# A change to a kernel

A Trainium2 kernel in raw Bass for eight cores. Each change is traced through the code before it is run; then its result is given, and at the end why.

## The inputs

From the reference program:

~~~python
kernel_name = 'mk_conv_seq_d2_conv_nhwc256_r4_4aea4e'
~~~

The reference program's inputs, by name, type and shape, before any split over the cores:

~~~text
x: float32 [32, 56, 56, 64]
L0_conv_kernel: float32 [3, 3, 64]
L1_conv_afno_w1: float32 [2, 16, 4, 32]
L1_conv_afno_b1: float32 [2, 16, 32]
L1_conv_afno_w2: float32 [2, 16, 32, 4]
L1_conv_afno_b2: float32 [2, 16, 4]
L1_conv_wq: float32 [64, 64]
L1_conv_bq: float32 [64]
L1_conv_wk: float32 [64, 64]
L1_conv_bk: float32 [64]
L1_conv_wv: float32 [64, 64]
L1_conv_bv: float32 [64]
L1_conv_lnk_g: float32 [8, 8]
L1_conv_lnk_b: float32 [8, 8]
L1_conv_lnv_g: float32 [8, 8]
L1_conv_lnv_b: float32 [8, 8]
L1_conv_wo: float32 [64, 64]
L1_conv_bo: float32 [64]
L1_conv_w_up: float32 [512, 64]
L1_conv_b_up: float32 [512]
L1_conv_w_down: float32 [64, 512]
L1_conv_b_down: float32 [64]
L1_conv_n1_g: float32 [64]
L1_conv_n1_b: float32 [64]
L1_conv_n2_g: float32 [64]
L1_conv_n2_b: float32 [64]
L1_conv_n3_g: float32 [64]
L1_conv_n3_b: float32 [64]
~~~

## The kernel

This version passes the check below. Parts that the changes do not touch are left out, as marked.

~~~python
from contextlib import ExitStack
import numpy as np
import concourse.bass as bass
import concourse.mybir as mybir
F32 = mybir.dt.float32
I32 = mybir.dt.int32
ALU = mybir.AluOpType
ACT = mybir.ActivationFunctionType
AX_X = mybir.AxisListType.X
B, H, W, C = 32, 56, 56, 64
CORES = 8
BC = B // CORES
PAIRS = BC // 2
TOK = H * W
KW = W // 2 + 1
FREQ = KW * H
NB, EXP, HEADS = 16, 8, 8
BS, DH = C // NB, C // HEADS
HID = BS * EXP
RELU_DVE = [(1, 3, 5, 7)] * 8
FF = C * EXP
EPS, LAM = 1e-5, 0.01
P = 128
BANK = 512
T2 = 2 * W
NT = H // 2
CH = 8 * W
NCH = TOK // CH
# ... lines 29 to 34 left out
CHUNK_OF = [2 * (j % ROW_TILES) + j // ROW_TILES for j in range(HC)]
ST_BANKS = [(len(STEPS) * HC + g) % 6 for g in range(6)] + [6, 7]
UC = FF // P
KV_JOBS = NT // 2
KV_AHEAD, KV_LAG = 6, 6
LN1_FROM = NCH - 2
# ... lines 41 to 55 left out
NEXT_BANKS = (5, 6)
NEXT_DVE = NCH - 2
# ... lines 58 to 60 left out
ZW = KW * 2
DW = 2 * ZW
KP = (KW + 1) // 2
HS = 64
# ... lines 65 to 101 left out
        k_centre=centre, k_centre_head=np.eye(P) - same_head / DH,
# ... lines 103 to 125 left out
        rows = slice(n * BS, (n + 1) * BS)
# ... lines 127 to 162 left out
        at, parts = 0, []
# ... lines 164 to 171 left out
def build(nc, x, out, groups, places):
    ctx = ExitStack()
    with ctx:
        def sb(name, shape, dt=F32):
            return ctx.enter_context(nc.sbuf_tensor(name, shape, dt))
        stored = ctx.enter_context(nc.semaphore("stored"))
        sems = []
        def sem(name):
            s = ctx.enter_context(nc.semaphore(name))
            sems.append(s)
            return s
# ... lines 183 to 187 left out
        wt = {n: group_sb[group][0:shape[0], at:at + shape[1]] for n, (group, at, shape) in places.items()}
        eye = wt["k_eye"]
        v_fix, v_first, wo_c, rest_g, k_sel, v_sel, o_sel = (big[:, used + n * P:used + (n + 1) * P] for n in range(7))
        kv_c = big[:, used + 7 * P:used + 9 * P]
        l1_w = sb("l1_w", [P, 2 * P])
        up_w = sb("up_w", [P, FF])
        col = {n: wt["w_cols"][:, i:i + 1] for i, n in enumerate(
            ["n1_g", "n1_b", "n2_g", "n2_b", "n3_g", "n3_b", "bq", "bk", "bv", "bo", "lnv_g", "lnv_b", "b_down"])}
        kv_w = sb("kv_w", [P, 2 * P])
        wo_v, wq_g, gc = sb("wo_v", [P, P]), sb("wq_g", [P, P]), sb("gc", [P, P])
        cb0, qb = sb("cb0", [P, 1]), sb("qb", [P, 1])
        y_b = sb("y_b", [P, 1])
        kvb_col = sb("kvb_col", [P, 2])
        up_b = sb("up_b", [P, UC])
# ... lines 202 to 208 stand in the diff
        tk = sb("tk", [P, 2 * KP * P])
        tk_tile = tk[:, :].rearrange("p (t c) -> p t c", c=P)
        tk_part = tk[:, :].rearrange("p (k r c) -> p k r c", k=KP, c=P)
        parts = sb("parts", [P, 4 * FREQ])
# ... lines 213 to 227 left out
        sx = sb("sx", [P, 2 * KW * HS])
# ... lines 229 to 232 left out
        ln_sum, ln_std, ln_rstd = (sb("ln_" + n, [P, NT * 2]) for n in ("sum", "std", "rstd"))
        kv_sum, kv_std = (sb("kv_" + n, [P, 2, BANK // DH]) for n in ("sum", "std"))
        tap_p = sb("tap_p", [P, (NCH - NEXT_DVE) * CH])
        kv_rstd = sb("kv_rstd", [P, 4, BANK // DH])
        eps, gelu_ready = sb("eps", [P, 1]), sb("gelu_ready", [P, 1])
        ln_half, ln_prod = sb("ln_half", [P, NT * 2]), sb("ln_prod", [P, NT * 2])
        kv_masked, kvt = sb("kv_masked", [P, P]), sb("kvt", [P, P])
# ... lines 240 to 253 stand in the diff
            sem(n) for n in ("dw_mm", "dw_out", "dc_in", "zw_ready", "zt_mm", "zt_act", "zt_dve", "dh_mm", "f_act", "f_dve"))
        v_dve, v_pool = sem("v_dve"), sem("v_pool")
        m_in = [sem(f"m_in{n}") for n in range(len(QUARTERS))]
        l1_mm, relu_act, relu_dve, l2_mm, over_out, spec_out = (
# ... lines 258 to 265 stand in the diff
            sem(n) for n in ("kvt_ready", "kv_chain", "t1_mm", "t1_out", "mix_mm", "mix_ready"))
        x4_mm, x4_kept, ln3_sq, ln3_sum, ln3_guess, ln3_rstd, ln3_out = (
            sem(n) for n in ("x4_mm", "x4_kept", "ln3_sq", "ln3_sum", "ln3_guess", "ln3_rstd", "ln3_out"))
        ut_mm, u_act, u_dve, up_mm, gelu_out, down_mm, res_out, o_out = (
            sem(n) for n in ("ut_mm", "u_act", "u_dve", "up_mm", "gelu_out", "down_mm", "res_out", "o_out"))
        all_sems = range(sems[0].num, sems[-1].num + 1)
        assert len(all_sems) == len(sems)
        def bank(b, n, parts=P):
            return ps[0:parts, b, 0:n]
# ... lines 275 to 291 left out
        def norm_values(eng, t, done):
            src, by = head_tiles(t, 1)
# ... lines 294 to 344 left out
        def tap_regions(conv, i, row, n):
            (r0, r1, c0, c1), src = tap_area(taps_from(row)[i], row, n)
            to, image = (a[:, :].rearrange("p (h w) -> p h w", w=W)[:, r0:r1, c0:c1] for a in (conv, xin))
            assert i or (r0, r1, c0, c1) == (row, row + n, 0, W)
            return to, to if i else image, src
# ... lines 350 to 355 left out
        def conv_tap(dve, conv, i, row, n):
            to, before, src = tap_regions(conv, i, row, n)
            dve.scalar_tensor_tensor(to, src, tap_weight(i, row), before, ALU.mult, ALU.add).then_inc(conv_done, 1)
# ... lines 359 to 361 left out
        def deviations(act, first, last, done):
            at = slice(first * 8, last * 8)
            act.activation(ln_std[0:T2, at], ln_sum[0:T2, at], ACT.Sqrt, bias=eps[0:T2, :]).then_inc(done, 1)
        def inverses(dve, first, last, done):
            at = slice(first * 8, last * 8)
            dve.reciprocal(ln_rstd[0:T2, at], ln_std[0:T2, at]).then_inc(done, 1)
        def ln1_product(pe, x1_next, g):
            if g == 0:
                pe.wait_ge(conv_done, len(TAPS))
            if g < 2:
                pe.wait_ge(o_out, LN1_FROM - 1)
            if g == NEXT_DVE:
                pe.wait_ge(conv_pool, len(TAPS))
            if g >= 2:
                pe.wait_ge(ln1_out, g - 1)
            for s in range(4):
                t = 4 * g + s
                mm = pe.matmul(ps[0:T2, NEXT_BANKS[g % 2], s * P:(s + 1) * P], x1_next[:, t * T2:(t + 1) * T2],
                               wt["k_centre"][:, :], start=True, stop=True)
            mm.then_inc(ln1_mm, 1)
        def ln1_square(act, g):
            act.wait_ge(ln1_mm, g + 1)
            if g >= 2:
                act.wait_ge(ln1_sum, g - 1)
            act.activation(sq[0:T2, g % 2, :], bank(NEXT_BANKS[g % 2], BANK, T2), ACT.Square, scale=C ** -0.5)\
# ... lines 387 to 398 stand in the diff
            pe.wait_ge(x_norm, g + 1)
            if g >= 5:
                pe.wait_ge(dw_out, g - 4)
            for s in range(4):
                mm = pe.matmul(ps[:, DW_BANKS[g % 5], s * DW:(s + 1) * DW], tk_tile[0:T2, 4 * g + s, :],
                               wt["k_dft_w"][:, :], start=True, stop=True)
            mm.then_inc(dw_mm, 1)
        def row_transform_copy(act, g):
            act.wait_ge(dw_mm, g + 1)
            act.activation(zw[:, :, 8 * g:8 * g + 8, :].rearrange("p k h r -> p h k r"),
                           bank(DW_BANKS[g % 5], 4 * DW).rearrange("p (h k r) -> p h k r", h=8, r=2), ACT.Copy,
                           scale=col["n1_g"]).then_inc(dw_out, 1)
        X_PARTS = ((47, 9, low_in), (15, 32, mid_in), (0, 15, top_in))
        DVE_ROWS = ((48, 8), (0, 16))
# ... lines 413 to 418 stand in the diff
            @block.sync
            def _(sp):
                sp.dma_start(group_sb["first"][:, :], groups["first"]).then_inc(first_in, 16)
                for row, n, arrived in X_PARTS:
                    at = slice(row * W, (row + n) * W)
                    sp.dma_start(xin[:, at], x[0, :, at]).then_inc(arrived, 16)
# ... lines 425 to 437 stand in the diff
                pool.memset(vhat[:, :, :, :], 1.0)
                pool.memset(khat[:, :, :, :], 1.0)
                pool.memset(spec[:, :, :, H:HS], 0.0)
                pool.wait_ge(second_in, 16)
                pool.tensor_tensor(y_b[:, :], col["b_down"], col["n3_b"], ALU.add)
                pool.tensor_scalar(dc_b[:, :], col["n1_b"], float(np.sqrt(W)), None, ALU.mult)
                pool.tensor_scalar(dc_s[:, :], col["n1_b"], float(np.sqrt(TOK)), None, ALU.mult)
                pool.wait_ge(kept_in, 16)
# ... lines 446 to 450 left out
            def _(pe):
                def conv_taps(which):
                    for t in which:
                        for c in range(4):
                            row = 8 * (PE_BLOCK + c)
                            if t < 0:
                                area = (row, row + 8, 0, W)
                                src = xin[:, :].rearrange("p (h w) -> p h w", w=W)[:, row:row + 8, :]
                            else:
                                area, src = tap_area(t, row, 8)
                            r0, r1, c0, c1 = (area[0] - row, area[1] - row, area[2], area[3])
                            for r in range(4):
                                lanes = slice(32 * r, 32 * r + 32)
                                to = ps[32 * c:32 * c + 32, r, 0:CH].rearrange("p (h w) -> p h w", w=W)[:, r0:r1, c0:c1]
# ... lines 465 to 468 left out
                def centre_tiled():
                    pe.wait_ge(prep_in, 16)
                    pe.wait_ge(conv_act, 4)
                    for s in range(4):
                        for r in range(4):
                            for c in range(4):
# ... lines 475 to 477 left out
                                if s == r == 3:
                                    mm.then_inc(ln1_mm, 1)
                def centre(i):
                    pe.wait_ge(second_in, 16)
# ... lines 482 to 492 stand in the diff
                    mm.then_inc(dw_mm, 1)
                def weight_products():
                    pe.wait_ge(prep_in, 16)
                    pe.matmul(ps[:, PREP_BANK, 0:P], wt["w_wk"][:, :], wt["k_centre_head"][:, :], start=True, stop=True)
                    pe.matmul(ps[:, PREP_BANK, P:2 * P], wt["w_wv"][:, :], wt["k_centre_head"][:, :], start=True, stop=True)
                    pe.matmul(ps[:, PREP_BANK, 2 * P:3 * P], wt["w_wo"][:, :], wt["k_centre"][:, :], start=True, stop=True)
                    for n, name in enumerate(("w_wkT", "w_wvT", "w_wqT")):
                        pe.matmul(ps[:, PREP_BANK, 3 * P + n:3 * P + n + 1], wt[name][:, :], col["n2_b"], start=True, stop=True)
                    for u in range(UC):
                        mm = pe.matmul(ps[:, PREP_BANK, 3 * P + 3 + u:3 * P + 4 + u], wt["w_up"][:, u * P:(u + 1) * P],
# ... lines 503 to 508 stand in the diff
                    pe.matmul(ps[:, FOLD_BANK, 0:P], k_sel[:, :], wt["k_centre_head"][:, :], start=False, stop=False)
                    pe.matmul(ps[:, FOLD_BANK, P:2 * P], v_sel[:, :], wt["k_centre_head"][:, :], start=False, stop=True)
                    pe.matmul(ps[:, FOLD_BANK, 2 * P:3 * P], rest_g[:, :], wt["k_centre"][:, :], start=True, stop=False)
# ... lines 512 to 518 stand in the diff
                pe.wait_ge(low_in, 16)
                conv_taps(range(-1, 5))
                centre(0)
                conv_taps(range(5, len(TAPS)))
                centre(1)
# ... lines 524 to 534 stand in the diff
                act.activation(ln_std[:, 0:1], eps[:, :], ACT.Sqrt)
                def conv_copy(r):
                    act.wait_ge(conv_mm, 1)
                    act.activation(conv_place(r), bank(r, CH), ACT.Copy).then_inc(conv_act, 1)
                def square(i):
                    act.wait_ge(ln1_mm, i + 1)
                    if i >= 2:
# ... lines 542 to 547 stand in the diff
                def spectrum_copy(i):
                    act.wait_ge(dw_mm, i + 1)
                    h = 8 * LN1_ORDER[i]
                    act.activation(zw[:, :, h:h + 8, :].rearrange("p k h r -> p h k r"),
                                   bank(LN1_BANKS[i], 4 * DW).rearrange("p (h k r) -> p h k r", h=8, r=2), ACT.Copy,
                                   scale=col["n1_g"]).then_inc(dw_out, 1)
                def layer1_sign(oi):
                    dst, src = (a[:, :].rearrange("p (c o m) -> p c o m", o=2, m=C)[:, :, oi, :] for a in (l1_w, wt["w_l1"]))
                    act.wait_ge(prep_in, 16)
# ... lines 557 to 559 left out
                def layer2_sign():
                    act.wait_ge(kept_in, 16)
                    minus = wt["w_l2"][64:128, :].rearrange("p (c o m) -> p c o m", o=2, m=16)[:, :, 0, :]
                    act.activation(minus, minus, ACT.Copy, scale=-1.0)
                def weight_scales():
                    act.wait_ge(prep_in, 16)
                    act.activation(rest_g[:, :], wt["k_image_rest"][:, :], ACT.Copy, scale=col["n2_g"])
                    act.activation(v_fix[:, :], wt["k_head_rest"][:, :], ACT.Copy, scale=col["lnv_g"])
# ... lines 568 to 597 stand in the diff
                up_scale()
# ... lines 599 to 629 stand in the diff
                    dve.wait_ge(ln1_sq, i + 1)
                    squares_sum(dve, LN1_ORDER[i], sq[0:T2, i % 2, :], ln1_sum)
                def norm(i):
                    blk = LN1_ORDER[i]
                    dve.wait_ge(ln1_std, i + 1)
                    inverses(dve, blk, blk + 1, ln1_rstd)
                    dve.wait_ge(ln1_rstd, i + 1)
                    dve.tensor_tensor(tk[0:T2, blk * BANK:(blk + 1) * BANK].rearrange("p (n c) -> p n c", c=C),
# ... lines 638 to 643 stand in the diff
                                  wt["k_eye32"].unsqueeze(1).broadcast_to([P, len(TAPS), 32]),
                                  wt["w_conv"].unsqueeze(2).broadcast_to([P, len(TAPS), 32]), ALU.mult).then_inc(diag_out, 1)
                dve.wait_ge(low_in, 16)
                for i, (row, n) in enumerate(DVE_ROWS):
                    for t in range(len(TAPS)):
                        if i and not t:
                            dve.wait_ge(mid_in, 16)
# ... lines 651 to 657 stand in the diff
                sums(2)
                norm(1)
                norm(2)
                sums(3)
                sums(4)
                norm(3)
                sums(5)
                norm(4)
# ... lines 666 to 678 stand in the diff
            with nc.Block() as block:
                @block.sync
                def _(sp):
                    if not final:
                        sp.dma_start(xin[:, :], x[pair + 1, :, :]).then_inc(x_in, 16)
                    for n in range(len(QUARTERS)):
                        sp.wait_ge(f_act, n + 1)
                        sp.wait_ge(f_dve, n + 1)
                        for b in range(2):
                            for ri in range(2):
                                sp.dma_start(*moved(b, ri, quarter(n))).then_inc(m_in[n], 16)
                    for c, n in STORES:
                        at = slice(c * CH, (c + n) * CH)
                        sp.wait_ge(o_out, c + n)
                        sp.dma_start(out[pair, :, at], ostage[:, at]).then_inc(stored, 16)
                @block.tensor
                def _(pe):
# ... lines 696 to 734 left out
                    def spectrum_transposes(g):
# ... lines 736 to 742 left out
                        for k in st_pairs(g):
                            n = pair_rows(k)
                            for b in range(2):
                                o, at = ((k % 2) * 2 + b) * P, (b * KW + 2 * k) * HS
# ... lines 747 to 761 left out
                    for part in range(4):
# ... lines 763 to 765 left out
                        for i in range(4):
                            for ri, name in enumerate(("k_idft_re", "k_idft_im")):
                                for odd in range(2):
                                    k = 8 * part + 2 * i + odd
                                    if k < KW:
                                        rows = slice(odd * HS, odd * HS + H)
                                        mm = pe.matmul(ps[:, ST_BANKS[2 * part + odd], i * T2:(i + 1) * T2],
                                                       tk_part[rows, k // 2, ri, :], wt[name][rows, :],
                                                       start=(ri == 0), stop=(ri == 1))
                                        if ri == 1 and k in last:
                                            mm.then_inc(ih_mm, 1)
                    pe.wait_ge(v_out, 8)
# ... lines 778 to 784 stand in the diff
                        if t >= 6:
                            pe.wait_ge(kc_out, t - 5)
                        for s in range(2):
                            at = (2 * t + s) * T2
                            mm = pe.matmul(ps[0:T2, t % 6, s * 2 * P:(s + 1) * 2 * P], x3[:, at:at + T2],
                                           kv_w[:, :], start=True, stop=True)
                        mm.then_inc(kv_mm, 1)
                    def keep_busy(n):
                        for _ in range(n):
                            pe.matmul(bank(7, 2 * P), wt["k_centre"][:, :], wt["w_down"][:, 0:2 * P], start=True, stop=True)
                    def kv_products(t):
                        pe.wait_ge(k_hat, t + 1)
                        wait_values(pe, t)
                        for s in range(2):
# ... lines 799 to 829 stand in the diff
                        if t >= KV_LAG:
                            kv_products(t - KV_LAG)
                        if t >= KV_JOBS:
# ... lines 833 to 835 left out
                    pe.matmul(bank(0, P), kvt[:, :], wo_v[:, :], start=True, stop=True).then_inc(t1_mm, 1)
                    keep_busy(1)
                    pe.wait_ge(t1_out, 1)
                    pe.matmul(bank(1, P), wq_g[:, :], t1[:, :], start=True, stop=True).then_inc(mix_mm, 1)
# ... lines 840 to 901 left out
                    for c in range(whole_chunks(final)[-1] + 1, NCH):
                        for half in range(2):
# ... lines 904 to 906 left out
                            if half == 0 and c + 1 < NCH:
                                u_transposes(c + 1)
                            if (c, half) == (LN1_FROM, 0) and not final:
# ... lines 910 to 916 stand in the diff
                    for u in range(UC):
                        down(NCH - 1, u)
                    if not final:
                        pe.wait_ge(gelu_out, NCH * 2 * UC)
                        pe.wait_ge(o_out, LN1_FROM)
# ... lines 922 to 924 left out
                def _(act):
                    for g in range(0, 8, 2):
                        first, n = KW_JOBS[g]
                        act.wait_ge(zt_mm, g + 1)
                        act.activation(tk_tile[0:T2, first:first + n, :],
                                       bank(g, n * P, T2).rearrange("p (k c) -> p k c", c=P), ACT.Copy).then_inc(zt_act, 1)
                    for g in range(0, 8, 2):
# ... lines 932 to 934 left out
                        act.activation(*frequencies(g), ACT.Copy).then_inc(f_act, 1)
                    def hidden(step, half):
                        cols = QUARTERS[STEPS[step][0]][1] * H
                        wait_hid_slot(act, step, half)
                        for c in range(half * ROW_TILES, (half + 1) * ROW_TILES):
                            if c not in RELU_DVE[step]:
                                job = step * HC + c
                                act.wait_ge(l1_mm, job + 1)
                                act.activation(f_hid[:, step % 2, c, 0:cols], bank(job % 6, cols), ACT.Relu,
                                               bias=wt["b_l1"][:, CHUNK_OF[c]:CHUNK_OF[c] + 1]).then_inc(relu_act, 1)
# ... lines 945 to 951 left out
                    def spectrum_copies(g):
                        act.wait_ge(st_mm, g + 1)
                        for k in st_pairs(g):
                            cp = act.activation(*st_copy(k), ACT.Copy)
# ... lines 956 to 965 left out
                    for g in range(0, NT // 4, 2):
                        act.wait_ge(vt_mm, g + 1)
                        act.activation(tk[0:DW, g * BANK:(g + 1) * BANK], bank(g, BANK, DW), ACT.Copy).then_inc(vt_act, 1)
                    def kv_square(t):
                        act.wait_ge(kv_mm, t + 1)
                        if t >= 4:
                            act.wait_ge(kv_summed, t - 3)
                        act.activation(kv_sq[0:T2, t % 4, :], bank(t % 6, BANK, T2), ACT.Square, scale=DH ** -0.5)\
                            .then_inc(kv_sqd, 1)
                    def kv_copy(t):
                        if t >= 6:
                            act.wait_ge(k_hat, t - 5)
                            wait_values(act, t - 6)
                        act.activation(kc[0:T2, t % 6, :], bank(t % 6, BANK, T2), ACT.Copy).then_inc(kc_out, 1)
                    def kv_deviation(t):
                        act.wait_ge(kv_summed, t + 1)
                        if t >= 2:
# ... lines 983 to 1006 stand in the diff
                        kv_deviation(t)
                        if t + 2 < KV_JOBS:
                            kv_copy(t + 2)
                    def ln3_square(g):
                        act.wait_ge(x4_mm, g + 1)
                        act.activation(x4_sq[0:T2, g, :], bank(g, BANK, T2), ACT.Square, scale=C ** -0.5).then_inc(ln3_sq, 1)
                    def x4_copy(g):
                        act.activation(tk[0:T2, g * BANK:(g + 1) * BANK], bank(g, BANK, T2), ACT.Copy).then_inc(x4_kept, 1)
                    def u_copy(c):
                        act.wait_ge(ut_mm, c + 1)
                        wait_u_slot(act, c)
                        act.activation(u_sb[:, c % U_SLOTS, :], bank(XT_BANK, CH), ACT.Copy).then_inc(u_act, 1)
# ... lines 1019 to 1025 left out
                    for c in range(NCH):
                        if c == 1:
                            act.wait_ge(ln3_sum, NT // 4)
                        if c >= 2:
                            act.wait_ge(down_mm, c - 1)
                        for j in range(2 * UC):
                            job = c * 2 * UC + j
                            act.wait_ge(up_mm, job + 1)
                            act.activation(m_hid[:, c % 2, j, :], bank(banks[job], CH), ACT.Gelu,
                                           bias=up_b[:, j // 2:j // 2 + 1]).then_inc(gelu_out, 1)
# ... lines 1036 to 1044 left out
                def _(dve):
# ... lines 1046 to 1090 left out
                    for part in range(4):
                        for i, (_, ks, held) in enumerate(inverse_banks(part)):
                            at = slice(ks[0], ks[-1] + 1, 2)
                            rows = vw[:, :, at, :].rearrange("p h k r -> p k h r")
                            dve.wait_ge(ih_mm, 2 * part + i + 1)
                            dve.tensor_tensor(rows, bank(held, len(ks) * T2).rearrange("p (k h r) -> p k h r", h=H, r=2),
                                              zw[:, at, :, :], ALU.add).then_inc(v_out, 1)
                    for g in range(1, NT // 4, 2):
                        dve.wait_ge(vt_mm, g + 1)
                        dve.tensor_copy(tk[0:DW, g * BANK:(g + 1) * BANK], bank(g, BANK, DW)).then_inc(vt_dve, 1)
                    def kv_squares_sum(t):
                        dve.wait_ge(kv_sqd, t + 1)
                        if t >= 2:
                            dve.wait_ge(kv_stdd, t - 1)
                        dve.tensor_reduce(kv_sum[0:T2, t % 2, :],
                                          kv_sq[0:T2, t % 4, :].rearrange("p (n c) -> p n c", c=DH), AX_X, ALU.add)\
                           .then_inc(kv_summed, 1)
# ... lines 1108 to 1112 left out
                        dve.reciprocal(kv_rstd[0:T2, t % 4, :], kv_std[0:T2, t % 2, :]).then_inc(kv_rstdd, 1)
                    def values(t):
                        dve.wait_ge(kv_rstdd, t + 1)
                        dve.wait_ge(kc_out, t + 1)
# ... lines 1117 to 1133 stand in the diff
                            dve.tensor_tensor(
                                tk[0:T2, g * BANK:(g + 1) * BANK].rearrange("p (n c) -> p n c", c=C)[:, :, 1:],
# ... lines 1136 to 1143 stand in the diff
                        if t <= KV_JOBS:
                            kv_inverse(t - 1)
                        if t >= 2 and t - 2 in VALUES_DVE:
                            values(t - 2)
                    dve.wait_ge(kv_acc, KV_JOBS)
                    dve.tensor_tensor(kv_masked[:, :], bank(6, P), gk[:, :], ALU.mult).then_inc(kv_chain, 1)
                    dve.wait_ge(kv_chain, 1)
                    dve.scalar_tensor_tensor(kvt[:, :], bk[:, :], ps[:, 6, P:P + 1], kv_masked[:, :],
                                             ALU.mult, ALU.add).then_inc(kvt_ready, 1)
                    dve.wait_ge(t1_mm, 1)
                    dve.tensor_copy(t1[:, :], bank(0, P)).then_inc(t1_out, 1)
                    dve.wait_ge(mix_mm, 1)
                    dve.tensor_tensor(mix[:, :], bank(1, P), gc[:, :], ALU.add).then_inc(mix_ready, 1)
# ... lines 1157 to 1159 left out
                    def ln3_inverses(batch):
                        first, last = LN3_BATCHES[batch]
                        at = slice(first * 8, last * 8)
# ... lines 1163 to 1191 left out
                    def output(c):
                        at = slice(c * CH, (c + 1) * CH)
                        dve.wait_ge(down_mm, c + 1)
                        dve.wait_ge(res_out, c + 1)
                        dve.tensor_tensor(ostage[:, at], bank(down_banks[c], CH), ostage[:, at], ALU.add).then_inc(o_out, 1)
# ... lines 1197 to 1208 left out
                    for c in range(NCH):
                        if U_ACT < c + 1 < NCH and (final or c not in whole_chunks(final)):
                            u_copy(c + 1)
                        if not final:
                            for t in range(taps_done, taps_done + NEXT_TAPS[c]):
                                if t == 0:
# ... lines 1215 to 1221 stand in the diff
                        if c >= 1 and (final or c < LN1_FROM):
                            output(c - 1)
                        if not final:
                            for u in range(UC):
# ... lines 1226 to 1236 left out
                @block.gpsimd
                def _(pool):
                    if not final:
# ... lines 1240 to 1246 stand in the diff
                            pool.tensor_scalar(product, src, tap_weight(t, rows[0]), None, ALU.mult).then_inc(tap_out, 1)
                            pool.wait_ge(tap_out, t + 1)
                            pool.tensor_tensor(to, before, product, ALU.add).then_inc(conv_pool, 1)
                    for t in range(NT // 4):
                        pool.wait_ge(iw_mm, t + 1)
                        pool.memset(tk[0:T2, t * BANK:(t + 1) * BANK].rearrange("p (n c) -> p n c", c=C)[:, :, 0:1], 1.0)\
                            .then_inc(ones_out, 1)
                    for t in range(KV_JOBS):
# ... lines 1255 to 1258 left out
                        src, by = head_tiles(t, 0)
                        pool.tensor_tensor(khat[0:T2, t % 3, :, 0:P].rearrange("p s (h d) -> p s h d", d=DH), src,
                                           by.broadcast_to([T2, 2, P // DH, DH]), ALU.mult).then_inc(k_hat, 1)
                        if t not in VALUES_DVE:
                            norm_values(pool, t, v_pool)
                    def residual(c):
                        if c == 0 and pair > 0:
                            pool.wait_ge(stored, 16 * len(STORES) * pair)
# ... lines 1267 to 1291 left out
~~~

## The check

Each version is built for the chip and then run in the instruction-level simulator with its race detector on. The run must end, and the outputs must be finite and agree with the reference within bounds. A version can fail by a data race, a semaphore race, a deadlock, NaN or inf, wrong values, a read of memory that it has not written, or a refusal by the build. The simulator fills memory that was never written with NaN and refuses most reads of bytes that still belong to an earlier tile. The race detector takes semaphore waits and drains, with what follows from them, as order. Queue order serves between TensorE's matmuls and transposes, except in the row-tile case below; on another engine it does not order a compute instruction's write after an earlier compute instruction's read, whatever the distance. It also counts as data races, when nothing orders them, two engines on one PSUM bank and 32-partition quadrant, reads included; two matmuls from different row tiles of one tiling mode into one bank and quadrant; and two Pool instructions in which different Q7 cores both read or both write the same 16 partitions, the cores being counted from each operand's start partition. A wait on an engine's compute instruction covers its earlier compute instructions. Most reads of SBUF or PSUM bytes last written under another tensor's name are refused, padding included.

## Change 1, to the kernel above

~~~diff
--- before.py
+++ after.py
@@ -202,7 +202,8 @@
         shrink_lo, over_b = sb("shrink_lo", [P, 1]), sb("over_b", [P, 1])
         dc_b, dc_s = sb("dc_b", [P, 1]), sb("dc_s", [P, 1])
         xin = sb("xin", [P, TOK])
-        x1_of = [sb(f"x1_{pair}", [P, TOK]) for pair in range(PAIRS)]
+        x1 = sb("x1", [P, TOK])
+        c1 = sb("c1", [P, NT * P])
         flat = sb("flat", [P, H * ZW])
         zw = flat[:, :].rearrange("p (k h r) -> p k h r", h=H, r=2)
         x3 = flat[:, 0:TOK]
@@ -240,14 +241,15 @@
         t1 = sb("t1", [P, P])
         mix = sb("mix", [P, P])
         ps = ctx.enter_context(nc.psum_tensor("ps", [P, 8, BANK], F32))
-        first_in, second_in, mid_in, top_in, low_in, prep_in, kept_in, x1_in = (
-            sem(n) for n in ("first_in", "second_in", "mid_in", "top_in", "low_in", "prep_in", "kept_in", "x1_in"))
+        first_in, second_in, mid_in, top_in, low_in, prep_in, kept_in = (
+            sem(n) for n in ("first_in", "second_in", "mid_in", "top_in", "low_in", "prep_in", "kept_in"))
         diag_out, conv_mm, conv_act, tap_out, conv_pool = (
             sem(n) for n in ("diag_out", "conv_mm", "conv_act", "tap_out", "conv_pool"))
         eps_set, w_mm, w_act, w_sel, w_sign, w_fold_mm = (
             sem(n) for n in ("eps_set", "w_mm", "w_act", "w_sel", "w_sign", "w_fold_mm"))
         ones_out = sem("ones_out")
         x_in, conv_done = sem("x_in"), sem("conv_done")
+        x_kept, w_cols_out, fold_out = (sem(n) for n in ("x_kept", "w_cols_out", "fold_out"))
         ln1_mm, ln1_out, ln1_sq, ln1_sum, ln1_std, ln1_rstd, x_norm = (
             sem(n) for n in ("ln1_mm", "ln1_out", "ln1_sq", "ln1_sum", "ln1_std", "ln1_rstd", "x_norm"))
         dw_mm, dw_out, dc_in, zw_ready, zt_mm, zt_act, zt_dve, dh_mm, f_act, f_dve = (
@@ -258,8 +260,8 @@
             sem(n) for n in ("l1_mm", "relu_act", "relu_dve", "l2_mm", "over_out", "spec_out"))
         st_mm, st_act, st_dve, ih_mm, v_out, vt_mm, vt_act, vt_dve, iw_mm, x2_out = (
             sem(n) for n in ("st_mm", "st_act", "st_dve", "ih_mm", "v_out", "vt_mm", "vt_act", "vt_dve", "iw_mm", "x2_out"))
-        ln2_mm, ln2_sq, ln2_sum, ln2_std, ln2_rstd, ln2_out, x3_mm, x3_out = (
-            sem(n) for n in ("ln2_mm", "ln2_sq", "ln2_sum", "ln2_std", "ln2_rstd", "ln2_out", "x3_mm", "x3_out"))
+        ln2_sq, ln2_sum, ln2_std, ln2_rstd, ln2_out, x3_mm, x3_out = (
+            sem(n) for n in ("ln2_sq", "ln2_sum", "ln2_std", "ln2_rstd", "ln2_out", "x3_mm", "x3_out"))
         kv_mm, kc_out, kv_sqd, kv_summed, kv_stdd, kv_rstdd, k_hat, kv_acc = (
             sem(n) for n in ("kv_mm", "kc_out", "kv_sqd", "kv_summed", "kv_stdd", "kv_rstdd", "k_hat", "kv_acc"))
         kvt_ready, kv_chain, t1_mm, t1_out, mix_mm, mix_ready = (
@@ -387,12 +389,12 @@
                 .then_inc(ln1_sq, 1)
         def ln1_squares_sum(dve, g):
             dve.wait_ge(ln1_sq, g + 1)
-            dve.tensor_copy(tk[0:T2, g * BANK:(g + 1) * BANK], bank(NEXT_BANKS[g % 2], BANK, T2)).then_inc(ln1_out, 1)
+            dve.tensor_copy(c1[0:T2, g * BANK:(g + 1) * BANK], bank(NEXT_BANKS[g % 2], BANK, T2)).then_inc(ln1_out, 1)
             squares_sum(dve, g, sq[0:T2, g % 2, :], ln1_sum)
         def ln1_norm(dve, g):
-            tiles = tk[0:T2, g * BANK:(g + 1) * BANK].rearrange("p (n c) -> p n c", c=C)
+            tiles, kept = (a[0:T2, g * BANK:(g + 1) * BANK].rearrange("p (n c) -> p n c", c=C) for a in (tk, c1))
             dve.wait_ge(ln1_out, g + 1)
-            dve.tensor_tensor(tiles, tiles, ln_rstd[0:T2, g * 8:(g + 1) * 8].unsqueeze(2).broadcast_to([T2, 8, C]),
+            dve.tensor_tensor(tiles, kept, ln_rstd[0:T2, g * 8:(g + 1) * 8].unsqueeze(2).broadcast_to([T2, 8, C]),
                               ALU.mult).then_inc(x_norm, 1)
         DW_BANKS = (2, 3, 4, 7, 5)
         def row_transform(pe, g):
@@ -413,6 +415,7 @@
         PE_BLOCK = 2
         LN1_ORDER, LN1_BANKS = (6, 0, 1, 2, 3, 4, 5), (4, 5, 6, 0, 1, 2, 3)
         PREP_BANK, FOLD_BANK = 7, 4
+        KV_BIASES = 7
         def conv_place(r):
             return parts[:, r * CH:(r + 1) * CH]
         with nc.Block() as block:
@@ -425,13 +428,6 @@
                 sp.dma_start(group_sb["second"][:, :], groups["second"]).then_inc(second_in, 16)
                 sp.dma_start(group_sb["prep"][:, :], groups["prep"]).then_inc(prep_in, 16)
                 sp.dma_start(group_sb["kept"][:, :], groups["kept"]).then_inc(kept_in, 16)
-                for r in range(4):
-                    sp.wait_ge(conv_act, r + 1)
-                    for c in range(4):
-                        at = slice((PE_BLOCK + c) * CH, (PE_BLOCK + c + 1) * CH)
-                        sp.dma_start(x1_of[0][32 * r:32 * r + 32, at], conv_place(r)[32 * c:32 * c + 32, :])\
-                          .then_inc(x1_in, 16)
-                sp.wait_ge(x1_in, 256)
             @block.gpsimd
             def _(pool):
                 pool.memset(eps[:, :], EPS).then_inc(eps_set, 1)
@@ -482,11 +478,12 @@
                     pe.wait_ge(conv_done, len(TAPS) * (1 if LN1_ORDER[i] == 6 else 2))
                     for s in range(4):
                         t = 4 * LN1_ORDER[i] + s
-                        mm = pe.matmul(ps[0:T2, LN1_BANKS[i], s * P:(s + 1) * P], x1_of[0][:, t * T2:(t + 1) * T2],
+                        mm = pe.matmul(ps[0:T2, LN1_BANKS[i], s * P:(s + 1) * P], x1[:, t * T2:(t + 1) * T2],
                                        wt["k_centre"][:, :], start=True, stop=True)
                     mm.then_inc(ln1_mm, 1)
                 def rows_dft(i):
                     pe.wait_ge(x_norm, i + 1)
+                    pe.wait_ge(x_kept, i + 1)
                     for s in range(4):
                         mm = pe.matmul(ps[:, LN1_BANKS[i], s * DW:(s + 1) * DW], tk_tile[0:T2, 4 * LN1_ORDER[i] + s, :],
                                        wt["k_dft_w"][:, :], start=True, stop=True)
@@ -503,6 +500,7 @@
                                        wt["w_n3_b0"][:, :], start=True, stop=True)
                     mm.then_inc(w_mm, 1)
                 def folded_weights():
+                    pe.wait_ge(w_act, 2)
                     pe.wait_ge(w_sel, 2)
                     pe.wait_ge(dw_out, LN1_BANKS.index(FOLD_BANK) + 1)
                     pe.matmul(ps[:, FOLD_BANK, 0:2 * P], rest_g[:, :], kv_c[:, :], start=True, stop=False)
@@ -512,7 +510,6 @@
                     pe.matmul(ps[:, FOLD_BANK, 2 * P:3 * P], o_sel[:, :], wt["k_centre"][:, :], start=False, stop=True)
                     pe.matmul(ps[:, FOLD_BANK, 3 * P:4 * P], v_fix[:, :], wo_c[:, :], start=True, stop=False)
                     pe.matmul(ps[:, FOLD_BANK, 3 * P:4 * P], v_first[:, :], wo_c[:, :], start=False, stop=True)
-                    pe.wait_ge(w_sel, 3)
                     pe.matmul(ps[:, PREP_BANK, 0:P], wt["w_wqT"][:, :], rest_g[:, :], start=True, stop=True).then_inc(w_fold_mm, 1)
                 pe.wait_ge(diag_out, 1)
                 pe.wait_ge(mid_in, 16)
@@ -524,11 +521,9 @@
                 centre(2)
                 centre_tiled()
                 weight_products()
-                for i in range(5):
+                for i in range(7):
                     rows_dft(i)
                 folded_weights()
-                for i in range(5, 7):
-                    rows_dft(i)
             @block.scalar
             def _(act):
                 act.wait_ge(eps_set, 1)
@@ -542,6 +537,10 @@
                         act.wait_ge(ln1_sum, i - 1)
                     act.activation(sq[0:T2, i % 2, :], bank(LN1_BANKS[i], BANK, T2), ACT.Square, scale=C ** -0.5)\
                         .then_inc(ln1_sq, 1)
+                def keep(i):
+                    g = LN1_ORDER[i]
+                    act.wait_ge(ln1_mm, i + 1)
+                    act.activation(c1[0:T2, g * BANK:(g + 1) * BANK], bank(LN1_BANKS[i], BANK, T2), ACT.Copy).then_inc(x_kept, 1)
                 def deviation(i):
                     act.wait_ge(ln1_sum, i + 1)
                     deviations(act, LN1_ORDER[i], LN1_ORDER[i] + 1, ln1_std)
@@ -568,30 +567,7 @@
                     act.activation(v_first[:, :], wt["k_head_first"][:, :], ACT.Copy, scale=col["lnv_b"])
                     act.activation(cb0[:, :], col["bo"], ACT.Identity, bias=col["n2_b"]).then_inc(w_act, 1)
                     act.wait_ge(w_act, 1)
-                    act.activation(o_sel[:, :], wt["k_image_first"][:, :], ACT.Copy, scale=cb0[:, :])
-                def weight_copies():
-                    act.wait_ge(w_mm, 1)
-                    for n, name in enumerate(("bk", "bv")):
-                        act.activation(kvb_col[:, n:n + 1], ps[:, PREP_BANK, 3 * P + n:3 * P + n + 1], ACT.Identity, bias=col[name])\
-                            .then_inc(w_act, 1)
-                    act.activation(kv_c[:, :], ps[:, PREP_BANK, 0:2 * P], ACT.Copy)
-                    act.activation(wo_c[:, :], ps[:, PREP_BANK, 2 * P:3 * P], ACT.Copy)
-                    act.wait_ge(w_act, 3)
-                    for n, chosen in enumerate((k_sel, v_sel)):
-                        act.activation(chosen[:, :], wt["k_image_first"][:, :], ACT.Copy, scale=kvb_col[:, n:n + 1])\
-                            .then_inc(w_sel, 1)
-                def bias_copies():
-                    act.activation(qb[:, :], ps[:, PREP_BANK, 3 * P + 2:3 * P + 3], ACT.Identity, bias=col["bq"])
-                    act.wait_ge(kept_in, 16)
-                    for u in range(UC):
-                        cp = act.activation(up_b[:, u:u + 1], ps[:, PREP_BANK, 3 * P + 3 + u:3 * P + 4 + u], ACT.Identity,
-                                            bias=wt["b_up"][:, u:u + 1])
-                    cp.then_inc(w_sel, 1)
-                def folded_copies():
-                    act.wait_ge(w_fold_mm, 1)
-                    act.activation(kv_w[:, :], ps[:, FOLD_BANK, 0:2 * P], ACT.Copy)
-                    act.activation(gc[:, :], ps[:, FOLD_BANK, 2 * P:3 * P], ACT.Copy)
-                    act.activation(wo_v[:, :], ps[:, FOLD_BANK, 3 * P:4 * P], ACT.Copy)
+                    act.activation(o_sel[:, :], wt["k_image_first"][:, :], ACT.Copy, scale=cb0[:, :]).then_inc(w_act, 1)
                 act.wait_ge(second_in, 16)
                 layer1_sign(0)
                 layer1_sign(1)
@@ -599,31 +575,32 @@
                 square(0)
                 weight_scales()
                 layer2_sign()
+                keep(0)
                 deviation(0)
                 for r in range(4):
                     conv_copy(r)
                 square(1)
                 square(2)
+                keep(1)
                 deviation(1)
+                keep(2)
                 deviation(2)
                 square(3)
                 square(4)
-                weight_copies()
+                keep(3)
                 deviation(3)
                 square(5)
-                spectrum_copy(0)
+                keep(4)
                 deviation(4)
                 square(6)
+                spectrum_copy(0)
+                keep(5)
+                deviation(5)
+                keep(6)
+                deviation(6)
                 spectrum_copy(1)
-                deviation(5)
-                bias_copies()
-                spectrum_copy(2)
-                deviation(6)
-                spectrum_copy(3)
-                spectrum_copy(4)
-                folded_copies()
-                spectrum_copy(5)
-                spectrum_copy(6)
+                for i in range(2, 7):
+                    spectrum_copy(i)
             @block.vector
             def _(dve):
                 def sums(i):
@@ -638,6 +615,20 @@
                                       bank(LN1_BANKS[i], BANK, T2).rearrange("p (n c) -> p n c", c=C),
                                       ln_rstd[0:T2, blk * 8:(blk + 1) * 8].unsqueeze(2).broadcast_to([T2, 8, C]), ALU.mult)\
                        .then_inc(x_norm, 1)
+                def weight_copies():
+                    biases = wt["w_cols"][:, KV_BIASES:KV_BIASES + 2]
+                    dve.wait_ge(w_mm, 1)
+                    dve.tensor_tensor(kvb_col[:, :], ps[:, PREP_BANK, 3 * P:3 * P + 2], biases, ALU.add).then_inc(w_cols_out, 1)
+                    dve.tensor_copy(kv_c[:, :], ps[:, PREP_BANK, 0:2 * P])
+                    dve.tensor_copy(wo_c[:, :], ps[:, PREP_BANK, 2 * P:3 * P])
+                    dve.tensor_tensor(qb[:, :], ps[:, PREP_BANK, 3 * P + 2:3 * P + 3], col["bq"], ALU.add)
+                    dve.wait_ge(kept_in, 16)
+                    dve.tensor_tensor(up_b[:, :], ps[:, PREP_BANK, 3 * P + 3:3 * P + 3 + UC], wt["b_up"][:, :], ALU.add)\
+                       .then_inc(w_cols_out, 1)
+                    dve.wait_ge(w_cols_out, 2)
+                    for n, chosen in enumerate((k_sel, v_sel)):
+                        dve.tensor_scalar(chosen[:, :], wt["k_image_first"][:, :], kvb_col[:, n:n + 1], None, ALU.mult)\
+                           .then_inc(w_sel, 1)
                 dve.wait_ge(first_in, 16)
                 dve.tensor_copy(diag[:, 0:32], wt["k_eye32"][:, :])
                 dve.tensor_tensor(diag[:, 32:].rearrange("p (t c) -> p t c", c=32),
@@ -651,7 +642,7 @@
                             dve.wait_ge(top_in, 16)
                         if t or i:
                             dve.wait_ge(conv_done, i * len(TAPS) + t)
-                        conv_tap(dve, x1_of[0], t, row, n)
+                        conv_tap(dve, x1, t, row, n)
                 sums(0)
                 norm(0)
                 sums(1)
@@ -666,13 +657,17 @@
                 sums(6)
                 norm(5)
                 norm(6)
+                weight_copies()
                 dve.wait_ge(w_fold_mm, 1)
-                dve.scalar_tensor_tensor(wq_g[:, :], wt["k_image_first"][:, :], qb[:, :], ps[:, PREP_BANK, 0:P], ALU.mult, ALU.add)
+                dve.tensor_copy(kv_w[:, :], ps[:, FOLD_BANK, 0:2 * P])
+                dve.tensor_copy(gc[:, :], ps[:, FOLD_BANK, 2 * P:3 * P])
+                dve.tensor_copy(wo_v[:, :], ps[:, FOLD_BANK, 3 * P:4 * P])
+                dve.scalar_tensor_tensor(wq_g[:, :], wt["k_image_first"][:, :], qb[:, :], ps[:, PREP_BANK, 0:P], ALU.mult, ALU.add)\
+                   .then_inc(fold_out, 1)
         nc.all_engine_barrier(sems_to_clear=all_sems)
         gk, bk = wt["r_lnk_g"], wt["r_lnk_b"]
         for pair in range(PAIRS):
             final = pair == PAIRS - 1
-            x1 = x1_of[pair]
             banks, down_banks = UP_BANKS[final], DOWN_BANKS[final]
             def last_up(held, before):
                 return before - banks[:before][::-1].index(held)
@@ -778,7 +773,8 @@
                     for g in range(NT // 4):
                         for s in range(4):
                             t = 4 * g + s
-                            mm = pe.transpose(ps[0:DW, g, s * P:(s + 1) * P], sx[:, t * DW:(t + 1) * DW], eye[:, :])
+                            mm = pe.matmul(ps[0:DW, g, s * P:(s + 1) * P], sx[:, t * DW:(t + 1) * DW], wt["k_centre"][:, :],
+                                           start=True, stop=True)
                         mm.then_inc(vt_mm, 1)
                     def kv(t):
                         pe.wait_ge(x3_out, min(t + 1, NCH))
@@ -799,31 +795,21 @@
                             mm = pe.matmul(bank(6, P + 2), vhat[0:T2, t % 3, s, :], khat[0:T2, t % 3, s, :],
                                            start=(t == 0 and s == 0), stop=(t == KV_JOBS - 1 and s == 1))
                         mm.then_inc(kv_acc, 1)
-                    for t in range(NT // 4 + 5):
+                    for t in range(NT // 4 + 4):
                         if t < NT // 4:
                             wait_shared(pe, vt_act, vt_dve, t)
-                            for s in range(4):
-                                mm = pe.matmul(ps[:, t, s * T2:(s + 1) * T2], tk_tile[0:DW, 4 * t + s, :],
-                                               wt["k_idft_w"][:, :], start=True, stop=True)
-                            mm.then_inc(iw_mm, 1)
-                        if 2 <= t < NT // 4 + 2:
-                            g = t - 2
-                            pe.wait_ge(x2_out, g + 1)
-                            for s in range(4):
-                                at = (4 * g + s) * T2
-                                mm = pe.matmul(ps[0:T2, g, s * P:(s + 1) * P], x1[:, at:at + T2],
-                                               wt["k_centre"][:, :], start=True, stop=True)
-                            mm.then_inc(ln2_mm, 1)
-                        if t >= 5:
-                            g = t - 5
+                            pe.matmul(bank(t, BANK, T2), wt["k_idft_w"][:, :], tk[0:DW, t * BANK:(t + 1) * BANK],
+                                      start=True, stop=True).then_inc(iw_mm, 1)
+                        if t >= 4:
+                            g = t - 4
                             pe.wait_ge(ln2_out, g + 1)
                             pe.wait_ge(ones_out, g + 1)
                             for s in range(4):
                                 mm = pe.transpose(ps[:, g, s * T2:(s + 1) * T2], tk_tile[0:T2, 4 * g + s, :],
                                                   eye[0:T2, 0:T2])
                             mm.then_inc(x3_mm, 1)
-                        if t >= 6:
-                            kv(t - 6)
+                        if t >= 5:
+                            kv(t - 5)
                     for t in range(KV_AHEAD, KV_JOBS + KV_LAG):
                         if t < KV_JOBS:
                             kv(t)
@@ -910,7 +896,7 @@
                                 pe.wait_ge(ln3_out, NT // 4)
                             for u in us:
                                 if (c - LN1_FROM) * UC + u in range(NT // 4) and not final:
-                                    ln1_product(pe, x1_of[pair + 1], (c - LN1_FROM) * UC + u)
+                                    ln1_product(pe, x1, (c - LN1_FROM) * UC + u)
                             if c >= 2:
                                 for u in us:
                                     down(c - 1, u)
@@ -983,24 +969,24 @@
                             act.wait_ge(kv_rstdd, t - 1)
                         act.activation(kv_std[0:T2, t % 2, :], kv_sum[0:T2, t % 2, :], ACT.Sqrt, bias=eps[0:T2, :])\
                             .then_inc(kv_stdd, 1)
-                    for t in range(NT // 4 + 3):
+                    for t in range(NT // 4 + 2):
                         if t < NT // 4:
-                            act.wait_ge(ln2_mm, t + 1)
+                            act.wait_ge(x2_out, t + 1)
                             if t >= 2:
                                 act.wait_ge(ln2_sum, t - 1)
                             act.activation(sq[0:T2, t % 2, :], bank(t, BANK, T2), ACT.Square, scale=C ** -0.5).then_inc(ln2_sq, 1)
                         if 1 <= t <= NT // 4:
                             act.wait_ge(ln2_sum, t)
                             deviations(act, t - 1, t, ln2_std)
-                        if t >= 3:
-                            g = t - 3
+                        if t >= 2:
+                            g = t - 2
                             act.wait_ge(x3_mm, g + 1)
                             act.activation(x3[:, g * CH:(g + 1) * CH], bank(g, CH), ACT.Copy).then_inc(x3_out, 1)
-                        if t >= 6:
-                            kv_square(t - 6)
-                            kv_copy(t - 6)
-                        if t >= 8:
-                            kv_deviation(t - 8)
+                        if t >= 5:
+                            kv_square(t - 5)
+                            kv_copy(t - 5)
+                        if t >= 7:
+                            kv_deviation(t - 7)
                     for t in range(2, KV_JOBS):
                         if t + 2 < KV_JOBS:
                             kv_square(t + 2)
@@ -1117,17 +1103,17 @@
                         if t >= 3:
                             dve.wait_ge(kv_acc, t - 2)
                         norm_values(dve, t, v_dve)
-                    for t in range(NT // 4 + 3):
+                    for t in range(NT // 4 + 2):
                         if t < NT // 4:
-                            at = slice(t * CH, (t + 1) * CH)
                             dve.wait_ge(iw_mm, t + 1)
-                            dve.tensor_tensor(x1[:, at], bank(t, CH), x1[:, at], ALU.add).then_inc(x2_out, 1)
-                        if 2 <= t < NT // 4 + 2:
-                            a = t - 2
+                            dve.tensor_tensor(bank(t, BANK, T2), bank(t, BANK, T2), c1[0:T2, t * BANK:(t + 1) * BANK],
+                                              ALU.add).then_inc(x2_out, 1)
+                        if 1 <= t < NT // 4 + 1:
+                            a = t - 1
                             dve.wait_ge(ln2_sq, a + 1)
                             squares_sum(dve, a, sq[0:T2, a % 2, :], ln2_sum)
-                        if t >= 3:
-                            g = t - 3
+                        if t >= 2:
+                            g = t - 2
                             dve.wait_ge(ln2_std, g + 1)
                             inverses(dve, g, g + 1, ln2_rstd)
                             dve.wait_ge(ln2_rstd, g + 1)
@@ -1136,8 +1122,8 @@
                                 bank(g, BANK, T2).rearrange("p (n c) -> p n c", c=C)[:, :, 1:],
                                 ln_rstd[0:T2, g * 8:(g + 1) * 8].unsqueeze(2).broadcast_to([T2, 8, C - 1]), ALU.mult)\
                                .then_inc(ln2_out, 1)
-                        if t >= 8:
-                            kv_squares_sum(t - 8)
+                        if t >= 7:
+                            kv_squares_sum(t - 7)
                     for t in range(1, KV_JOBS + 2):
                         if 2 <= t < KV_JOBS:
                             kv_squares_sum(t)
@@ -1215,7 +1201,7 @@
                                     dve.wait_ge(x_in, 16)
                                 else:
                                     dve.wait_ge(conv_done, t)
-                                conv_tap(dve, x1_of[pair + 1], t, 0, 8 * NEXT_DVE)
+                                conv_tap(dve, x1, t, 0, 8 * NEXT_DVE)
                                 if c in whole_chunks(final) and t == taps_done:
                                     u_copy(c + 1)
                             taps_done += NEXT_TAPS[c]
@@ -1240,7 +1226,7 @@
                         rows = (8 * NEXT_DVE, H - 8 * NEXT_DVE)
                         pool.wait_ge(x_in, 16)
                         for t in range(len(TAPS)):
-                            to, before, src = tap_regions(x1_of[pair + 1], t, *rows)
+                            to, before, src = tap_regions(x1, t, *rows)
                             product = tap_product(t, *rows, tap_p[:, :])
                             if t:
                                 pool.wait_ge(conv_pool, t)
~~~

### Trace

1. Hunks in order.
- Buffers: `x1_of` (two [128, 3136]) becomes one `x1`, plus `c1` [128, 3584].
- Semaphores: `x1_in` and `ln2_mm` go; `x_kept`, `w_cols_out`, `fold_out` come.
- `ln1_squares_sum`/`ln1_norm`: the centred copy goes to `c1`, the normalised result to `tk`.
- `KV_BIASES = 7`. The SP loop moving `conv_place` into x1 is removed.
- PE first block: `rows_dft` waits `x_kept`; `folded_weights` waits `w_act` 2, drops `w_sel` 3, and runs after all seven `rows_dft`.
- ACT first block: `keep(i)` added; weight, bias and folded copies removed; `w_act` 2 comes from `o_sel`.
- DVE first block: `weight_copies`, three FOLD_BANK copies, `fold_out`.
- Pair loop: `vt` multiplies by `k_centre`; `iw` has swapped operands; the ln2 product is gone; the DVE adds `c1` into PSUM; PE, ACT and DVE loops shrink by one trip with shifted offsets.
- Next-pair convolution writes the single `x1`.

2. Space and indices. The two x1 took 25088 bytes per partition; now 12544 + 14336 = 26880, which is 1792 more. `big` and `f_hid` sizes are left out, so no total can be formed. `c1` is indexed to 7*512 = 3584, its exact width. The semaphore count rises by one; `all_sems` stays contiguous.

3. Does anything still read x1 chunks 2 to 5 in the first pair, now unwritten? DVE_ROWS cover rows 48..55 and 0..15, that is chunks 6, 0, 1. `centre(0..2)` reads LN1_ORDER 6, 0, 1. Chunks 2..5 are centred by `centre_tiled`, after `pe.wait_ge(conv_act, 4)`; its operand lines are left out, but it is unchanged and cannot have used the DMA result, since it waits on `prep_in` and `conv_act`, not on `x1_in`. The other printed readers of the first pair's chunks 2 to 5 were the ln2 product and the x2 addition, both removed; `ln1_product` reads x1 only after the next-pair taps have written it. That closes on printed lines.

4. Are `keep(i)` on ACT and `norm(i)` on DVE reading one PSUM bank unordered? `norm` has `dve.wait_ge(ln1_std, i + 1)`. In the ACT list, keep(0) precedes deviation(0), keep(1) deviation(1), and so on to keep(6), deviation(6). A wait on `deviation(i)` covers the earlier ACT instruction. The bank has no ACT reader left when the DVE arrives.
PE overwrites it in `rows_dft(i)` after both `x_norm` i+1 and `x_kept` i+1. Square(i) is earlier on ACT than keep(i).

5. Deadlock in the first block, by hand. ACT: square0, keep0, dev0 (needs sums0), conv copies, square1, square2 (ln1_sum 1), keep1, dev1 (sums1, behind norm0, which needs std 1: there). keep2, dev2 needs sums2. square3 and square4 need ln1_sum 2 and 3. dev3 needs sums3, behind norm1 and norm2 (std 3: there). square5 needs ln1_sum 4; dev4 needs sums4. square6 needs 5. spectrum_copy(0) needs dw_mm 1: PE has finished centre_tiled and weight_products, and x_norm 1 is given. dev5 needs sums5, behind norm3 (std 4). dev6 needs sums6, behind norm4 (std 5). Then norm5 and norm6 follow and all `rows_dft` pass. No cycle.

6. Weight path. DVE waits `w_mm` 1, reads bank 7 columns 3P, 3P+1 plus `w_cols` 7:9. The list puts bq at 6, bk at 7, bv at 8: correct. `w_mm` follows PE waits on `second_in` and `prep_in`, so the group data is ordered. UC = 4, so `up_b` [128,4] matches 3P+3 to 3P+7. `b_up` is guarded by `kept_in`. The pointer scalar `kvb_col` is read after `dve.wait_ge(w_cols_out, 2)`.
The `w_sel` 2 increments come last, so PE's wait covers kv_c, wo_c, k_sel, v_sel, qb. `w_act` 2 sits on `o_sel` and covers rest_g, v_fix, v_first. Each DVE operation has at most one PSUM tensor.

7. Does `folded_weights` overwrite data in use? Bank 4: `dw_out` >= 1 means spectrum_copy(0) has read it. Bank 7, 0:P: DVE's read is covered by `w_sel` 2. DVE's copies from both banks wait `w_fold_mm`, the last PE product. ACT still reads banks 5, 6, 0..3 only. PE reaches `folded_weights` after x_norm 7, and DVE reaches weight_copies after norm6 without needing PE beyond `rows_dft(0)`: it advances. `fold_out` has no waiter; the all-engine barrier precedes the clear, exactly where the last `dw_out` increment also stands unwaited. The barrier's own text is not printed, but both need it to cover outstanding engine work.

8. Layout of the new ln2 algebra. `vt`: lhsT sx tile [128, 116], rhs k_centre [128,128], output [116,128]: the centred spectrum transposed. `iw`: lhsT k_idft_w [116,112], rhs tk[0:116, 512 columns], output [112, 512], one bank, one matmul. Column s*128+c is token tile 4t+s, which is how `c1` is stored. centre(x1 + y) = centre(x1) + centre(y), so the bank holds what the old ln2 product gave. `x3` then comes from the normalised value as before. Whether a left-out line still wants x2 is not visible; no printed line does.

9. In-place add: `tensor_tensor(bank, bank, c1)` has one PSUM and one SBUF input, fp32 output: legal under the PSUM page. ACT squares bank t after x2_out t+1. DVE's norm of bank g waits `ln2_std` g+1, later on ACT than square(g). PE transposes into bank g after `ln2_out` g+1. No two engines meet in a bank.
`sq[t%2]`: ACT waits ln2_sum t-1, so sum t-2 is done.

10. Trip counts. PE range 11: transposes g = 0..6 at t = 4..10, kv(0..5) at t = 5..10, then KV_AHEAD = 6. ACT range 9: x3 copies g = 0..6 at t = 2..8, kv_square/copy 0..3 at 5..8, deviations 0, 1 at 7, 8; the next loop begins at 2 and squares t+2 = 4. DVE: squares sums 0, 1 at 7, 8, then from 2. These join exactly.
Waits at t = 2: ACT wants x3_mm 1 from PE trip 4, needing ln2_out 1 from DVE trip 2, needing ln2_std 1 from ACT trip 1. Middle, ACT trip 5: kv_mm 1 from PE trip 5, needing ln2_out 2 (DVE 3) and x3_out 1 (ACT 2). Last, ACT 8: x3_mm 7 from PE 10; ln2_out 7 from DVE 8, needing ln2_std 7 (ACT 7) and, for the last sum, kv_sqd 2 (ACT 6); PE 9 needs x3_out 5 (ACT 6). Every chain goes backwards.
kv(t) writes bank t after x3_out t+1, so bank reuse is covered; bank 6 is free once kv(6) has waited x3_out 7.

11. Reuse across pairs. x1's PE reads end before the barrier; next-pair taps rewrite it after. PAIRS = 2, so no third user. `c1` for the next pair is written by DVE after its own ln2 reads: x2_out, ACT square, `dve.wait_ge(ln2_sq, ...)` order them, so no bare queue order is relied on. `tk` is now first written at `ln1_norm`, later than before and after `ln1_out`; it still follows its former readers. `ones_out` memsets follow `iw_mm` t+1, which still counts seven.

12. Weighing: no fault was found. The riskiest new access is `keep(i)` against `norm(i)` on one bank, closed by keep standing before deviation in ACT order and `dve.wait_ge(ln1_std, i + 1)`. Residual risk lies in left-out users of x1 and in the 1792 bytes. The forecast is a pass.

Verdict before the run: it passes the check (chance of passing: 87 in 100).

### Result

The version passed the check.

## Why change 1 passed

A near version failed with a data race:

~~~text
PsumBankConflict: PSUM bank conflict (core 0): DVE READ(ps) and the earlier Activation READ(ps) both use PSUM bank 5, partitions 0-31, and nothing orders them: the earlier instruction is Activation instruction #22 and engine DVE is only synchronized with Activation instructions through #19.
Prior Instruction I-414 : ACT Activation wait:S[ln1_mm]>=2 out=[dt.float32@c1_set:[[3584, 112], [1, 512]]] in=[dt.float32@ps_set+2560:[[4096, 112], [1, 512]], 0, 1, 0] func=ActivationFunctionType.Copy  update:S[x_kept]++1
[cut]
~~~

From that version to this one:

~~~diff
--- before.py
+++ after.py
@@ -576,4 +576,5 @@
                 weight_scales()
                 layer2_sign()
+                keep(0)
                 deviation(0)
                 for r in range(4):
@@ -581,22 +582,22 @@
                 square(1)
                 square(2)
+                keep(1)
                 deviation(1)
+                keep(2)
                 deviation(2)
-                for i in range(3):
-                    keep(i)
                 square(3)
                 square(4)
+                keep(3)
                 deviation(3)
                 square(5)
+                keep(4)
                 deviation(4)
                 square(6)
-                keep(3)
+                spectrum_copy(0)
+                keep(5)
                 deviation(5)
-                spectrum_copy(0)
-                keep(4)
+                keep(6)
                 deviation(6)
                 spectrum_copy(1)
-                keep(5)
-                keep(6)
                 for i in range(2, 7):
                     spectrum_copy(i)
~~~

The easiest place to break was the new ACT read `keep(i)`, because DVE `norm(i)` reads the same PSUM bank. The only wait that can order `norm(i)` after ACT's `keep(i)` is `dve.wait_ge(ln1_std, i + 1)`, which is met by `deviation(i)`. A wait on an engine's compute instruction covers that engine's earlier compute instructions, so each `keep(i)` is safe because it stands in front of `deviation(i)`. The check's text gives the rule, two engines on one bank and quadrant, reads included, and the PSUM page agrees for the chip.

In the near version `deviation(1)`, `deviation(2)`, then `keep(0)` and `keep(1)` followed one another. The message names ACT #22, a Copy from `ps_set+2560`, which is bank 5 = `LN1_BANKS[1]`, with `ln1_mm` >= 2, so it is `keep(1)`. DVE was synchronized only through #19, which by counting back is `deviation(1)`. The DVE reader is not named, but in the printed lines of this block `norm(1)` is the only DVE instruction that reads bank 5, and its wait `ln1_std` >= 2 is met by exactly `deviation(1)`.

The reverse order was missing too, since `deviation(2)` waits only for `sums(2)`, which stands before `norm(1)`. `keep(0)` was ordered even there: `deviation(1)` waits for `sums(1)`, which follows `norm(0)`. Moving `keep(1)` in front of `deviation(1)` closes the reported pair.

The trace in hindsight. The forecast was right. Step 4 decided it: it paired `keep(i)` with `norm(i)` on one bank and closed the pair with the ACT order and `dve.wait_ge(ln1_std, i + 1)`. The near version kept the wait but lacked that ACT order for `keep(1)`. 

Recounted and agreeing: 1792 bytes of growth, one more semaphore, `bq` at 6 with `bk` and `bv` at 7 and 8, 11 PE trips, 9 ACT trips, and the join at `kv_square(4)`.

Steps 2, 3, 7 and 8 leaned on left-out lines: the total space, the operand in `centre_tiled`, the barrier's text, and other readers of x1 or x2. The pass settles these doubts for the simulator.

To carry over. When a second engine gains a read of a PSUM bank that another engine also reads, check that the new read stands, in its own queue, before the instruction whose semaphore the other reader waits on. A shared wait on the producing matmul does not order the two readers.
